# A change to a kernel

A Trainium2 kernel in Tile for eight cores. Each change is traced through the code before it is run; then its result is given, and at the end why.

## The inputs

From the reference program:

~~~python
kernel_name = 'mk_conv_seq_d4_conv_nchw512_2cd87b'
~~~

The reference program's inputs, by name, type and shape, before any split over the cores:

~~~text
x: bfloat16 [4, 512, 32, 32]
L0_conv_Wp: bfloat16 [1536, 512]
L0_conv_bp: bfloat16 [1536]
L0_conv_Wo: bfloat16 [512, 512]
L0_conv_bo: bfloat16 [512]
L1_conv_wq: bfloat16 [64, 512]
L1_conv_bq: bfloat16 [64]
L1_conv_wk: bfloat16 [64, 512]
L1_conv_bk: bfloat16 [64]
L1_conv_wv: bfloat16 [512, 512]
L1_conv_bv: bfloat16 [512]
L1_conv_gamma: bfloat16 [1]
L2_conv_norm_w: bfloat16 [512]
L2_conv_w_qkv: bfloat16 [1536, 512]
L2_conv_b_qkv: bfloat16 [1536]
L2_conv_w_proj: bfloat16 [512, 512]
L2_conv_b_proj: bfloat16 [512]
L3_conv_norm_w: bfloat16 [512]
L3_conv_norm_b: bfloat16 [512]
L3_conv_qkv_w: bfloat16 [1536, 512]
L3_conv_qkv_b: bfloat16 [1536]
L3_conv_proj_w: bfloat16 [512, 512]
L3_conv_proj_b: bfloat16 [512]
~~~

## The kernel

This version passes the check below. Parts that the changes do not touch are left out, as marked.

~~~python
import math
from concourse import bass, mybir
from concourse.masks import make_identity
from concourse.replica_groups import get_cc_xor_peer_info
F32 = mybir.dt.float32
BF = mybir.dt.bfloat16
AF = mybir.ActivationFunctionType
ALU = mybir.AluOpType
AX = mybir.AxisListType
POOL = mybir.EngineType.Pool
SP = mybir.EngineType.SP
PE = mybir.EngineType.PE
ACT = mybir.EngineType.Activation
DVE = mybir.EngineType.DVE
NARM = 512
ds = bass.ds
def input_shard_spec():
    return {}
def _bits(m):
    return bin(m).count("1")
def safe_path(tc, ins, outs):
    nc = tc.nc
    V, S, G, T = nc.vector, nc.scalar, nc.gpsimd, nc.tensor
    mm = T.matmul
# ... lines 25 to 30 left out
    ):
        def bank(shape, dt=F32):
            return psM.tile(shape, dt, name="smm")
        ident = cp.tile([128, 128], BF, name="sident")
        make_identity(nc, ident[:])
        ones = cp.tile([128, 128], BF, name="sones")
        V.memset(ones[:], 1.0)
        mean_c = cp.tile([128, 128], BF, name="smean")
        V.memset(mean_c[:], 1.0 / 512)
        eps = cp.tile([128, 1], F32, name="seps")
        V.memset(eps[:], 1e-5)
        gmat = cp.tile([128, 128], F32, name="sgmat")
# ... lines 43 to 45 left out
        G.affine_select(out=gmat[:], in_=gmat[:], compare_op=ALU.is_ge, fill=0.0, base=15,
                        pattern=[[16, 8], [0, 16]], channel_multiplier=-1)
        def transposed(src, n, blocks, dst, p=128):
            pt = bank([128, blocks, n], BF)
            for b in range(blocks):
                T.transpose(pt[:, b, :], src(b), ident[0:n, 0:n])
            V.tensor_copy(dst, pt[:])
        def weight(name, rows):
            dst = cp.tile([128, 4, rows], BF, name="s" + name)
            for i in range(0, rows, 128):
                n = min(128, rows - i)
                nat = wp.tile([128, 512], BF, name="snat")
                ld(out=nat[0:n, :], in_=ins[name][i:i + n, :])
                transposed(lambda b: nat[0:n, b * 128:(b + 1) * 128], n, 4, dst[:, :, i:i + n])
            return dst
        def column(name, n, p=128):
            row = wp.tile([24, 128], BF, name="srow")
            ld(out=row[0:n, 0:p], in_=ins[name][:].rearrange("(a p) -> a p", p=p))
            pt = bank([p, n], BF)
            T.transpose(pt[:], row[0:n, 0:p], ident[0:n, 0:n])
            dst = cp.tile([p, n], F32, name="s" + name)
            V.tensor_copy(dst[:], pt[:])
            return dst
        def spread(name, lo, n, p=128):
            dst = cp.tile([p, n], BF, name="s" + name + "_s")
            ld(out=dst[:], in_=ins[name][lo:lo + n].partition_broadcast(p))
            return dst
# ... lines 73 to 82 left out
        gam = spread("L1_conv_gamma", 0, 1)
        def project(w, cols, src, half, n=128):
            ps = bank([n, 512])
            for b in range(4):
                mm(ps[:], lhsT=w[:, b, cols], rhs=src[:, b, half * 512:(half + 1) * 512], start=b == 0, stop=b == 3)
            return ps
        def tokens(src, nt, w, n):
            ps = bank([128, n])
            for b in range(4):
                mm(ps[:], lhsT=src[:, b, nt * 128:(nt + 1) * 128], rhs=w(b), start=b == 0, stop=b == 3)
            return ps
        def attend(q, k, v, n, dv, sc, dst):
            for qt in range(8):
                s = psS.tile([128, 1024], F32, name="ss")
# ... lines 97 to 100 left out
                mx = wp.tile([128, 1], F32, name="smx")
                V.tensor_reduce(mx[:], s[:], axis=AX.X, op=ALU.max)
                V.tensor_scalar_mul(mx[:], mx[:], -sc)
                p = wp.tile([128, 1024], BF, name="sp")
                den = wp.tile([128, 1], F32, name="sden")
                S.activation(p[:], s[:], AF.Exp, scale=sc, bias=mx[:], accum_out=den[:])
                V.reciprocal(den[:], den[:])
                pT = wp.tile([128, 8, 128], BF, name="spT")
# ... lines 109 to 114 left out
        def softplus(dst, src, bias, per_row, shape):
            x = wp.tile([128, 512], F32, name="sx")[0:shape[0], 0:shape[1]]
            e = wp.tile([128, 512], F32, name="se")[0:shape[0], 0:shape[1]]
            t = wp.tile([128, 512], F32, name="st")[0:shape[0], 0:shape[1]]
# ... lines 119 to 131 left out
        with tc.For_i(0, 4) as bi:
            xa = cp.tile([128, 4, 1024], BF, name="sxa")
            xb = cp.tile([128, 4, 1024], BF, name="sxb")
            xn = cp.tile([128, 4, 1024], BF, name="sxn")
            q = cp.tile([128, 4, 1024], BF, name="sq")
            k = cp.tile([128, 4, 1024], BF, name="sk")
            v = cp.tile([128, 8, 512], BF, name="sv")
            att = cp.tile([128, 8, 512], BF, name="satt")
            attT = cp.tile([128, 4, 1024], BF, name="sattT")
            ld(out=xa[:], in_=xr[:, ds(bi, 1), :, :].rearrange("p b t n -> p (b t) n"))
            def residual(w, bias, src, dst):
                for nt in range(8):
                    transposed(lambda b: att[:, nt, b * 128:(b + 1) * 128], 128, 4, attT[:, :, nt * 128:(nt + 1) * 128])
                for o in range(4):
                    for half in range(2):
                        hs = slice(half * 512, (half + 1) * 512)
                        ps = project(w, slice(o * 128, (o + 1) * 128), attT, half)
                        V.scalar_tensor_tensor(dst[:, o, hs], ps[:], bias[:, o:o + 1], src[:, o, hs], op0=ALU.add, op1=ALU.add)
# ... lines 150 to 162 left out
            kf = cp.tile([128, 8, 64], BF, name="skf")
# ... lines 164 to 171 left out
            kv = cp.tile([64, 512], BF, name="skv")
# ... lines 173 to 176 left out
            ksum = cp.tile([64, 1], F32, name="sksum")
            V.tensor_copy(ksum[:], pk[:])
            kden = cp.tile([64, 64], BF, name="skden")
            V.tensor_scalar(kden[:], ones[0:64, 0:64], ksum[:], 1e-6, op0=ALU.mult, op1=ALU.add)
            qf = cp.tile([64, 1024], BF, name="sqf")
            for half in range(2):
# ... lines 183 to 187 left out
                rd = wp.tile([64, 512], F32, name="srd")
                V.reciprocal(rd[:], pd[:])
                V.tensor_tensor(qf[:, hs], qf[:, hs], rd[:], op=ALU.mult)
            gt = cp.tile([128, 8], F32, name="sgt")
# ... lines 192 to 201 left out
            for half in range(2):
# ... lines 203 to 212 left out
                r = wp.tile([128, 512], F32, name="sr")
                S.activation(r[:], ps[:], AF.Ln, bias=eps[:])
                S.activation(r[:], r[:], AF.Exp, scale=-0.5)
                for b in range(4):
                    V.scalar_tensor_tensor(xn[:, b, hs], xn[:, b, hs], n2[:, b:b + 1], r[:], op0=ALU.mult, op1=ALU.mult)
            def qkv(w, bias, bias_r):
                for t, dst in ((0, q), (1, k)):
                    for o in range(4):
                        for half in range(2):
                            ps = project(w, slice(t * 512 + o * 128, t * 512 + (o + 1) * 128), xn, half)
                            V.tensor_scalar_add(dst[:, o, half * 512:(half + 1) * 512], ps[:], bias[:, 4 * t + o:4 * t + o + 1])
                for nt in range(8):
                    ps = tokens(xn, nt, lambda b: w[:, b, 1024:1536], 512)
                    V.tensor_tensor(v[:, nt, :], ps[:], bias_r[:], op=ALU.add)
# ... lines 227 to 229 left out
            st = cp.tile([128, 4, 2], F32, name="sst")
# ... lines 231 to 235 left out
            gs = cp.tile([128, 4, 2], F32, name="sgs")
            V.tensor_copy(gs[:], pg[:])
            ga = cp.tile([128, 2, 4], F32, name="sga")
# ... lines 239 to 253 left out
def kernel(tc, ins, outs):
    nc = tc.nc
    pid = nc.partition_id()
# ... lines 257 to 259 left out
    V, S, G, T = nc.vector, nc.scalar, nc.gpsimd, nc.tensor
    mm = T.matmul
    def after(ins, earlier):
        tc.add_manual_dep(ins.ins, earlier.ins.name, mybir.DependencyInfo(
            mybir.DependencyClass.NoSync, mybir.DependencyReason.DATA), reason="issue order")
        return ins
    def vec1(name):
        return ins[name][:]
    with tc.sbuf_pool(name="flags", bufs=1) as fp:
        flags = fp.tile([128, 8], F32, name="flags")
        V.memset(flags[:], 1.0)
        cnt = fp.tile([1, 1], mybir.dt.int32, name="cnt")
# ... lines 272 to 277 left out
        ):
            S.preload_act_table_set("natural_log_exp_and_others")
            rs_r = cp.tile([128, 2, 512], BF, name="rs_r")
            sx_r = cp.tile([128, 8], F32, name="sx_r")
            kx_r = cp.tile([128, 4, 64], BF, name="kx_r")
            sk_r = cp.tile([64, 1], F32, name="sk_r")
            AB = cp.tile([128, 8, 10, 64], BF, name="AB")
            x2_r = cp.tile([128, 4, 512], BF, name="x2_r")
            rk_r = cp.tile([128, 8], F32, name="rk_r")
            u_r = cp.tile([128, 4, 512], BF, name="u_r")
            x3_r = cp.tile([128, 4, 512], BF, name="x3_r")
            st_r = cp.tile([128, 4, 2], F32, name="st_r")
            r3_r = cp.tile([128, 4, 2, 256], BF, name="r3_r")
            fin = cp.tile([128, 4, 7, 2, 256], BF, name="fin")
# ... lines 292 to 294 left out
            x_own = cp.tile([128, 4, 512], BF, name="x_own")
            x_oth = cp.tile([128, 4, 512], BF, name="x_oth", tag="xo")
            wn0 = cp.tile([128, 6, 512], BF, name="wn0", tag="wn")
# ... lines 298 to 301 left out
            vq = cp.tile([2, 128], BF, name="vq")
# ... lines 303 to 306 left out
            woT = cp.tile([128, 4, 512], BF, name="woT", tag="woT")
            wqkT = cp.tile([128, 4, 128], BF, name="wqkT")
            wvT = cp.tile([128, 4, 512], BF, name="wvT", tag="wvT")
            w3T = cp.tile([128, 4, 6, 128], BF, name="w3T")
            wp3T = cp.tile([128, 4, 256], BF, name="wp3T")
# ... lines 312 to 320 left out
            for k, g_ in ((0, par), (1, oth)):
                ldT(out=wp3T[:, 2 * k:2 * k + 2, :], in_=ins["L3_conv_proj_w"][ds(par * 256, 256), ds(g_ * 256, 256)])
            with tc.collective(replica_groups=[list(range(8))], shared_outs=shared, sems=35) as cc:
                sem_i = [0]
                def next_sem():
                    sem_i[0] += 1
                    return cc.sems[sem_i[0] - 1]
                sent = next_sem()
                n_sent = [0]
                def pair_send(pairs, local=False):
                    sem = next_sem()
                    n_sent[0] += 16 * len(pairs) * local
                    for arm in tc.SwitchCoreId([POOL], n=NARM):
                        pi = get_cc_xor_peer_info(arm.logical, 1, node_id_4=arm.node_id_4)
                        for d, s in pairs:
                            cc.remote_dma(d, s, remote_sem=sem, local_sem=sent if local else None, pid=pi.peer_pid,
                                          routing_id=pi.peer_routing_id, dma_engine_mask=pi.peer_dma_mask)
                    cc.wait_inc(sem, 16 * len(pairs), acquire=[d for d, _ in pairs])
                ident = cp.tile([128, 128], BF, name="ident")
                make_identity(nc, ident[:])
                ones_c = cp.tile([128, 128], BF, name="ones_c")
                V.memset(ones_c[:], 1.0 / 512)
                ones_b = cp.tile([128, 128], BF, name="ones_b")
                V.memset(ones_b[:], 1.0)
                gmat = cp.tile([128, 128], F32, name="gmat")
# ... lines 346 to 350 left out
                warm = psP.tile([128, 512], F32, name="pp")
                for _ in range(36):
                    mm(warm[:, 0:128], lhsT=ones_b[:], rhs=ones_b[:], start=True, stop=True)
                vt = cp.tile([64, 128], BF, name="vt")
                V.memset(vt[:], 0.0)
                V_BO, V_BV0, V_BQ1, V_W2, V_BQ2, V_BV2, V_BP2, V_W3, V_B3, V_BQ3, V_BV3, V_BP3 = (
                    0, 4, 8, 9, 13, 17, 21, 25, 29, 33, 35, 39)
                def vrow(r0, src, n):
                    ld(out=vt[r0:r0 + n, :], in_=src)
                def rows(name):
                    return vec1(name).rearrange("(a p) -> a p", p=128)
# ... lines 362 to 377 left out
                w2q = cp.tile([128, 4, 512], BF, name="w2q", tag="w2q")
                w2v = cp.tile([128, 4, 512], BF, name="w2v", tag="w2v")
                w2ks = cp.tile([128, 4, 64], BF, name="w2ks")
                wps = cp.tile([64, 512], BF, name="wps")
                wbs = cp.tile([128, 64], BF, name="wbs")
# ... lines 383 to 388 left out
                bkr = cp.tile([128, 64], BF, name="bkr")
                G.memset(bkr[:], 0.0)
                ld(out=bkr[0:1, :], in_=vec1("L1_conv_bk").rearrange("(a p) -> a p", a=1))
                bv1 = cp.tile([64, 512], BF, name="bv1")
                ld(out=bv1[:], in_=vec1("L1_conv_bv").partition_broadcast(64))
                gam = cp.tile([128, 1], BF, name="gam")
                ld(out=gam[:], in_=vec1("L1_conv_gamma").partition_broadcast(128))
                def bank(shape, dt=F32, pool=psM):
                    return pool.tile(shape, dt, name="mm" if pool is psM else "pp")
                def keep(n, last):
                    pw = bank([128, 512], F32, psP)
                    for _ in range(n):
                        last = after(mm(pw[:], lhsT=ones_b[:], rhs=woT[:, 0, :], start=True, stop=True), last)
                def transpose4(src_blocks, pool=psM):
                    pt = bank([128, 4, 128], BF, pool)
                    for i, s in enumerate(src_blocks):
                        T.transpose(pt[:, i, :], s, ident[:])
                    return pt
                wT0 = cp.tile([128, 4, 3, 4, 64], BF, name="wT0", tag="wT")
                qT = [cp.tile([128, 2, 512], BF, name=f"qT{j}", tag=f"q{j}") for j in range(2)]
                kT = [cp.tile([128, 2, 512], BF, name=f"kT{j}", tag=f"k{j}") for j in range(2)]
                v_sb = cp.tile([128, 8, 4, 65], BF, name="v_sb", tag="v")
                V.memset(v_sb[:, :, :, 64:65], 1.0)
                onef = cp.tile([128, 1], F32, name="onef")
                V.memset(onef[:], 1.0)
                vec = cp.tile([128, 64], F32, name="vec")
                vecb = cp.tile([128, 64], BF, name="vecb")
                vqc = cp.tile([128, 2], F32, name="vqc")
                xh = [x_own, x_oth]
                def wt0_tile(i):
                    pt = transpose4([wn0[:, i, b * 128:(b + 1) * 128] for b in range(4)], psP if i > 2 else psM)
                    for s in range(2):
                        h, t = divmod(2 * i + s, 3)
                        V.tensor_copy(wT0[:, :, t, h, :], pt[:, :, s * 64:(s + 1) * 64])
                def l0_qk(j, t, half):
                    ps = bank([128, 512])
                    for b in range(4):
                        mm(ps[:], lhsT=wT0[:, b, t, 2 * j:2 * j + 2, :], rhs=xh[half][:, b, :], start=b == 0, stop=b == 3)
                    if t == 0:
                        V.tensor_scalar_add(qT[j][:, half, :], ps[:], vqc[:, j:j + 1])
                    else:
                        V.tensor_copy(kT[j][:, half, :], ps[:])
                def l0_v(nt):
                    ps = bank([128, 256])
                    half, o = divmod(nt, 4)
                    for b in range(4):
                        mm(ps[:], lhsT=xh[half][:, b, o * 128:(o + 1) * 128], rhs=wT0[:, b, 2, :, :], start=b == 0, stop=b == 3)
                    V.tensor_copy(v_sb[:, nt, :, 0:64], ps[:].rearrange("p (h d) -> p h d", h=4))
# ... lines 437 to 441 left out
                den0 = cp.tile([128, 8, 4], F32, name="den0")
                rs_s = cp.tile([128, 2, 512], BF, name="rs_s", tag="rs")
                rs_o = cp.tile([128, 2, 512], BF, name="rs_o", tag="ro")
                def l0_scores(j, half):
                    pT = wp.tile([128, 8, 2, 512], BF, name="pT", bufs=3)
                    for kt in range(8):
                        s = psS.tile([128, 2, 512], F32, name="s")
                        kh, ko = divmod(kt, 4)
                        for h in range(2):
                            hs = slice(h * 64, (h + 1) * 64)
                            mm(s[:, h, :], lhsT=kT[j][hs, kh, ko * 128:(ko + 1) * 128], rhs=qT[j][hs, half, :], start=True, stop=True)
                        S.activation(pT[:, kt, :, :], s[:], AF.Exp, scale=0.125)
                    return pT
                def l0_av(j, half, pT):
                    rq = wp.tile([128, 4, 128], BF, name="rq")
                    for h in range(2):
# ... lines 458 to 463 left out
                        V.tensor_copy(den0[:, k, :], av[:, :, 64])
                        rec = wp.tile([128, 4], F32, name="rec")
                        V.reciprocal(rec[:], den0[:, k, :])
                        V.tensor_tensor(rq[:, :, h * 64:(h + 1) * 64], av[:, :, 0:64],
                                        rec[:].unsqueeze(2).to_broadcast([128, 4, 64]), op=ALU.mult)
                    pt = transpose4([rq[:, qt, :] for qt in range(4)])
                    dst = rs_s if half else rs_o
                    V.tensor_copy(dst[:, j, :], pt[:].rearrange("p a b -> p (a b)"))
                    if half:
# ... lines 473 to 490 left out
                ab = cp.tile([128, 10, 64], BF, name="ab")
                G.memset(ab[:, 8:10, :], 0.0)
                wpsT = cp.tile([128, 4, 64], BF, name="wpsT")
# ... lines 494 to 517 left out
                cc.remote_dma_broadcast_einops(AB[:].rearrange("p r t f -> p r (t f)"), ab[:].rearrange("p t f -> p (t f)"),
                                               remote_sem=sem, repeat="R p f -> S p R f")
                cc.wait_inc(sem, 16, acquire=[AB[:]])
                A = cp.tile([128, 4, 8, 64], BF, name="A", tag="w2v")
                kor = cp.tile([1, 2, 8, 64], BF, name="kor")
# ... lines 523 to 529 left out
                am = cp.tile([128, 4], F32, name="am")
# ... lines 531 to 535 left out
                bo = cp.tile([128, 4], F32, name="bo")
# ... lines 537 to 546 left out
                kb = cp.tile([128, 4], BF, name="kb")
                ob = cp.tile([128, 4], F32, name="ob")
# ... lines 549 to 552 left out
                km = cp.tile([128, 1], F32, name="km")
# ... lines 554 to 556 left out
                x1 = cp.tile([128, 4, 512], BF, name="x1", tag="x1")
                sx = cp.tile([128, 8], F32, name="sx")
                xT = cp.tile([128, 4, 512], BF, name="xT", tag="sq")
                chunks = [(0, rs_o[:, 0, :]), (2, rs_r[:, 0, :]), (3, rs_r[:, 1, :]), (1, rs_o[:, 1, :])]
                px = [psS.tile([128, 2, 512], F32, name="s") for _ in range(2)]
# ... lines 562 to 579 left out
                mx1 = wp.tile([128, 4, 256], BF, name="mx1", bufs=1)
                V.tensor_tensor(mx1[:], x1[:, :, 0:256], x1[:, :, 256:512], op=ALU.max)
                kf = cp.tile([128, 4, 64], BF, name="kf")
# ... lines 583 to 588 left out
                qfb = cp.tile([64, 512], BF, name="qfb")
                psq = psS.tile([128, 2, 512], F32, name="s")
                for b in range(4):
                    mm(psq[0:64, 0, :], lhsT=wqkT[:, b, 0:64], rhs=x1[:, b, :], start=b == 0, stop=b == 3)
                qe = wp.tile([128, 512], F32, name="tt")[0:64]
# ... lines 594 to 596 left out
                spk = cp.tile([128, 512], F32, name="spk", tag="rb")[:, 0:256]
# ... lines 598 to 615 left out
                kfx = cp.tile([128, 4, 64], BF, name="kfx")
# ... lines 617 to 621 left out
                sk = cp.tile([64, 1], F32, name="sk")
# ... lines 623 to 629 left out
                skf = cp.tile([64, 1], F32, name="skf")
                V.tensor_tensor(skf[:], sk[:], sk_r[:], op=ALU.add)
                skb = cp.tile([64, 64], BF, name="skb")
# ... lines 633 to 640 left out
                kv = cp.tile([64, 512], BF, name="kv")
                V.scalar_tensor_tensor(kv[:], bv1[:], skf[:], pkv[:], op0=ALU.mult, op1=ALU.add)
                rn = cp.tile([128, 512], F32, name="rn", tag="rb")[0:64]
                S.activation(rn, psd[:], AF.Ln)
                S.activation(rn, rn, AF.Exp, scale=-1.0)
                qn = cp.tile([64, 512], BF, name="qn")
                V.tensor_tensor(qn[:], qfb[:], rn, op=ALU.mult)
                gt = cp.tile([128, 12], F32, name="gt")
# ... lines 649 to 651 left out
                gg = cp.tile([128, 4], F32, name="gg")
                V.tensor_scalar_mul(gg[:], gt[:, 8:12], gam[:])
                x2 = cp.tile([128, 6, 512], BF, name="x2", tag="wn")[:, 0:4, :]
# ... lines 655 to 662 left out
                pb = cp.tile([128, 2], F32, name="pb")
                V.tensor_tensor(pb[:], pbp[:], vec[:, V_BP3:V_BP3 + 2], op=ALU.add)
                eps2 = cp.tile([128, 1], F32, name="eps2")
                V.memset(eps2[:], 1e-5)
                sc2 = 512.0 ** -0.5
                sq = cp.tile([128, 4, 512], BF, name="sq", tag="sq")
                psm, psb = bank([128, 512]), bank([128, 512])
                pair_send([(x2_r[:], x2)])
                u_o = cp.tile([128, 4, 512], BF, name="u_o", tag="w2q")
                ups = [psS.tile([128, 2, 512], F32, name="s") for _ in range(2)]
# ... lines 673 to 680 left out
                rb = cp.tile([128, 512], F32, name="rb", tag="rb")
# ... lines 682 to 692 left out
                rbx = wp.tile([1, 2, 512], BF, name="rbx", tag="mx1", bufs=1)
# ... lines 694 to 696 left out
                rt = cp.tile([128, 4], F32, name="rt")
                rk = cp.tile([128, 8], F32, name="rk")
                def l2_rt():
                    for nt in range(4):
                        for n, t_ in enumerate((rbh, rbl)):
                            mm(pst[:, nt:nt + 1], lhsT=t_[:, nt * 128:(nt + 1) * 128], rhs=ones_b[0:1, 0:1], start=n == 0, stop=n == 1)
                    V.tensor_copy(rt[:], pst[:, 0:4])
                    V.tensor_scalar_mul(rk[:, 0:4], rt[:], sc2)
                    V.tensor_tensor(rk[:, 4:8], pst[:, 4:8], rk[:, 0:4], op=ALU.mult)
                    pair_send([(rk_r[:], rk[:])])
                g = cp.tile([128, 4, 512], BF, name="g", tag="x1")
# ... lines 708 to 717 left out
                p2 = wp.tile([128, 8, 2, 512], BF, name="pT", bufs=3)[:, :, 0, :]
                pa = cp.tile([128, 4, 512], BF, name="pa", tag="sq")
                for kt in range(8):
                    kx_, rk_, o = (x2, rk, kt) if kt < 4 else (x2_r, rk_r, kt - 4)
                    s = psS.tile([128, 2, 512], F32, name="s")
# ... lines 723 to 730 left out
                den2 = wp.tile([1, 512], F32, name="den2", tag="mx1", bufs=1)
# ... lines 732 to 734 left out
                rden = cp.tile([128, 512], F32, name="rden", tag="rb")
# ... lines 736 to 738 left out
                gs = cp.tile([128, 4, 2], F32, name="gs")
                gv = cp.tile([128, 4], F32, name="gv")
                ga = cp.tile([128, 4, 2], F32, name="ga")
                x3 = cp.tile([128, 4, 512], BF, name="x3", tag="xo")
                st = cp.tile([128, 4, 2], F32, name="st")
                xn = [cp.tile([128, 2, 512], BF, name=f"xn{b}", tag=f"xn{b}") for b in range(4)]
                sqj = cp.tile([128, 2, 512], BF, name="sqj", tag="rs")[:, 0]
                def l2_mm(o, kts):
                    for kt in kts:
                        ut, k = (u_o, kt) if kt < 4 else (u_r, kt - 4)
                        mm(l2_ps[o][:], lhsT=ut[:, k, o * 128:(o + 1) * 128], rhs=p2[:, kt, :], start=kt == 0, stop=kt == 7)
                def l2_tt(o):
                    tt[o] = wp.tile([128, 512], F32, name="tt")
                    V.tensor_tensor(tt[o][:], l2_ps[o][:], rden[:], op=ALU.mult)
                def l2_x3(o):
                    V.scalar_tensor_tensor(x3[:, o, :], tt[o][:], ob[:, o:o + 1], x2[:, o, :], op0=ALU.add, op1=ALU.add,
                                           accum_out=st[:, o, 0:1])
                    S.activation(sqj, x3[:, o, :], AF.Square, accum_out=st[:, o, 1:2])
                    pair_send([(st_r[:, o, :], st[:, o, :]), (x3_r[:, o, :], x3[:, o, :])])
                def gn_sums(b0, b1):
                    ps = psg[:, b0:b1, :]
                    mm(ps, lhsT=gmat[:], rhs=st[:, b0:b1, :], start=True, stop=False)
                    mm(ps, lhsT=gmat[:], rhs=st_r[:, b0:b1, :], start=False, stop=True)
                def gn_rstd(b0, b1):
                    V.tensor_scalar_mul(gs[:, b0:b1, :], psg[:, b0:b1, :], -1.0)
                    V.tensor_tensor(gv[:, b0:b1], gs[:, b0:b1, 0], gs[:, b0:b1, 0], op=ALU.mult)
                    V.tensor_tensor(gv[:, b0:b1], gv[:, b0:b1], gs[:, b0:b1, 1], op=ALU.add)
                    S.activation(gv[:, b0:b1], gv[:, b0:b1], AF.Ln, scale=-1.0, bias=eps2[:])
                    S.activation(gv[:, b0:b1], gv[:, b0:b1], AF.Exp, scale=-0.5)
                def gn_scale(b0, b1):
                    G.tensor_tensor(ga[:, b0:b1, 0], gv[:, b0:b1], vec[:, V_W3 + b0:V_W3 + b1], op=ALU.mult)
                    G.tensor_tensor(ga[:, b0:b1, 1], gs[:, b0:b1, 0], ga[:, b0:b1, 0], op=ALU.mult)
                    G.tensor_tensor(ga[:, b0:b1, 1], ga[:, b0:b1, 1], vec[:, V_B3 + b0:V_B3 + b1], op=ALU.add)
                def xn_own(b):
                    V.tensor_scalar(xn[b][:, ds(par, 1), :], x3[:, b, :].unsqueeze(1), ga[:, b, 0:1], ga[:, b, 1:2], op0=ALU.mult, op1=ALU.add)
                def xn_peer(b, act):
                    if act:
                        S.activation(xn[b][:, ds(oth, 1), :], x3_r[:, b, :].unsqueeze(1), AF.Identity, scale=ga[:, b, 0:1], bias=ga[:, b, 1:2])
                    else:
                        V.tensor_scalar(xn[b][:, ds(oth, 1), :], x3_r[:, b, :].unsqueeze(1), ga[:, b, 0:1], ga[:, b, 1:2], op0=ALU.mult, op1=ALU.add)
                q3 = [cp.tile([128, 2, 512], BF, name=f"q3{h}", tag=f"q{h}") for h in range(2)]
                k3 = [cp.tile([128, 2, 512], BF, name=f"k3{h}", tag=f"k{h}") for h in range(2)]
                v3 = cp.tile([128, 8, 2, 129], BF, name="v3", tag="v")
                V.memset(v3[:, :, :, 128:129], 1.0)
                def l3_qk(tiles, bs):
                    for b in bs:
                        for ps, cols in tiles:
                            for k, (h, t, half) in enumerate(cols):
                                mm(ps[:, k, :], lhsT=w3T[:, b, 2 * t + h, :], rhs=xn[b][:, half, :], start=b == 0, stop=b == 3)
                def l3_q_out(ps, half):
                    V.tensor_scalar_add(q3[0][:, half, :], ps[:, 0, :], vec[:, V_BQ3:V_BQ3 + 1])
                    S.activation(q3[1][:, half, :], ps[:, 1, :], AF.Identity, bias=vec[:, V_BQ3 + 1:V_BQ3 + 2])
                v_ins = []
                def l3_v(nt):
                    half, o = divmod(nt, 4)
                    ps = bank([128, 2, 128])
                    for b in range(4):
                        mm(ps[:], lhsT=xn[b][:, half, o * 128:(o + 1) * 128], rhs=w3T[:, b, 4:6, :], start=b == 0, stop=b == 3)
                    v_ins.append(V.tensor_copy(v3[:, nt, :, 0:128], ps[:]))
                den3 = cp.tile([128, 8, 2], F32, name="den3")
                r3_o = cp.tile([128, 4, 2, 256], BF, name="r3_o", tag="woT")
                fo = cp.tile([128, 4, 2, 256], BF, name="fo", tag="wvT")
                sc3 = 1.0 / math.sqrt(128.0)
                out = outs[0][:, :, :, :].rearrange("b (t p) h w -> p b t (h w)", p=128)
                def l3_scores(c, pT):
                    half, o = divmod(c, 2)
                    qs = slice(o * 256, (o + 1) * 256)
                    for kk in range(4):
                        s = psS.tile([128, 2, 2, 256], F32, name="s")
                        for u in range(2):
                            kh, ko = divmod(2 * kk + u, 4)
                            for h in range(2):
                                mm(s[:, u, h, :], lhsT=k3[h][:, kh, ko * 128:(ko + 1) * 128], rhs=q3[h][:, half, qs], start=True, stop=True)
                        S.activation(pT[:, 2 * kk:2 * kk + 2, :, qs], s[:], AF.Exp, scale=sc3)
                r3_ins = {}
                def av_mm(c, h):
                    av = bank([128, 2, 129])
                    pT = pT3[c // 2]
                    for q in range(2):
                        qs = slice((c % 2 * 2 + q) * 128, (c % 2 * 2 + q + 1) * 128)
                        for kt in range(8):
                            mm(av[:, q, :], lhsT=pT[:, kt, h, qs], rhs=v3[:, kt, h, :], start=kt == 0, stop=kt == 7)
                    rq = wp.tile([128, 2, 128], BF, name="rq3")
                    dd = den3[:, c * 2 + h, :]
                    V.tensor_copy(dd, av[:, :, 128])
                    rec = wp.tile([128, 2], F32, name="rec3")
                    V.reciprocal(rec[:], dd)
                    V.tensor_tensor(rq[:], av[:, :, 0:128], rec[:].unsqueeze(2).to_broadcast([128, 2, 128]), op=ALU.mult)
                    return rq
                def av_tr(c, h, rq):
                    pt = bank([128, 2, 128], BF, psP)
                    for q in range(2):
                        T.transpose(pt[:, q, :], rq[:, q, :], ident[:])
                    r3_ins[c] = (S.copy if c > 1 else V.tensor_copy)(r3_o[:, c, h, :], pt[:].rearrange("p a b -> p (a b)"))
                    if h:
                        pair_send([(r3_r[:, c], r3_o[:, c])], True)
                def out_mm(c, ps, ws):
                    for o in range(2):
                        for w in ws:
                            mm(ps[:, o, :], lhsT=wp3T[:, w, o * 128:(o + 1) * 128], rhs=(r3_o if w < 2 else r3_r)[:, c, w % 2, :],
                               start=w == 0, stop=w == 3)
                def out_add(c, ps):
                    for o in range(2):
                        V.scalar_tensor_tensor(fo[:, c, o, :], ps[:, o, :], pb[:, o:o + 1],
                                               xres[:, o, c // 2, c % 2 * 256:(c % 2 + 1) * 256], op0=ALU.add, op1=ALU.add)
                def out_send(c):
                    fsem[c] = [next_sem() for _ in range(4)]
                    for arm in tc.SwitchCoreId([POOL], n=NARM):
                        r = arm.logical % 8
                        if r:
                            pi = get_cc_xor_peer_info(arm.logical, r, node_id_4=arm.node_id_4)
                            cc.remote_dma(fin[:, c, r - 1], fo[:, c], remote_sem=fsem[c][r // 2], local_sem=sent, pid=pi.peer_pid,
                                          routing_id=pi.peer_routing_id, dma_engine_mask=pi.peer_dma_mask)
                def out_store(c, pieces, earlier=None):
                    for arm in tc.SwitchCoreId([POOL, SP], n=NARM):
                        if arm.logical % 8 == 0:
                            cols = slice(c * 256, (c + 1) * 256)
                            for b in pieces:
                                if b < 0:
                                    s_ = nc.sync.dma_start(out=out[:, 0, 0:2, cols], in_=fo[:, c])
                                else:
                                    rs = [r for r in (2 * b, 2 * b + 1) if r]
                                    inc = sum(_bits(get_cc_xor_peer_info(arm.logical + r, r, node_id_4=arm.node_id_4).peer_dma_mask) for r in rs)
                                    cc.wait_inc(fsem[c][b], inc, acquire=[fin[:, c, r - 1] for r in rs])
                                    s_ = nc.sync.dma_start(out=out[:, b, 4 - 2 * len(rs):4, cols],
                                                           in_=fin[:, c, rs[0] - 1:rs[-1]].rearrange("p r o n -> p (r o) n"))
                                if earlier is not None:
                                    tc.add_manual_dep(s_.ins, earlier.ins.name, mybir.DependencyInfo(
                                        mybir.DependencyClass.Sync, mybir.DependencyReason.DATA), reason="exchange first")
                def l3_av(c):
                    for h in range(2):
                        av_tr(c, h, av_mm(c, h))
                def l3_out(c):
                    ps = bank([128, 2, 256])
                    out_mm(c, ps, range(4))
                    out_add(c, ps)
                    out_send(c)
                fsem = [None] * 4
                psg = bank([128, 4, 2], F32, psP)
                l2_ps = [None] * 4
                with tc.manual_schedule(engines={PE, ACT, DVE}):
# ... lines 880 to 904 left out
                    kps = [(psS.tile([128, 2, 512], F32, name="s"), [(h, 1, g_) for g_ in range(2)]) for h in range(2)]
                    qps = [bank([128, 512]) for _ in range(2)]
                    def l3_kq(b):
                        l3_qk(kps, (b,))
                        for h in range(2):
                            mm(qps[h][:], lhsT=w3T[:, b, h, :], rhs=xn[b][:, 0, :], start=b == 0, stop=b == 3)
# ... lines 911 to 924 left out
                pT3 = [wp.tile([128, 8, 2, 512], BF, name="pT", bufs=3) for _ in range(2)]
                l3_scores(0, pT3[0])
                xres = cp.tile([128, 2, 2, 512], BF, name="xres", tag="x1")
# ... lines 928 to 932 left out
                qps = psS.tile([128, 2, 512], F32, name="s")
# ... lines 934 to 939 left out
                out_store(0, (-1, 0, 1, 2, 3))
                l3_scores(3, pT3[1])
                l3_out(1)
                rng = cp.tile([128, 8], F32, name="rng")
# ... lines 944 to 949 left out
                with tc.manual_schedule(engines={PE, ACT, DVE}):
# ... lines 951 to 953 left out
                    a = av_mm(3, 0)
                    av_tr(2, 1, b_)
                    b_ = av_mm(3, 1)
                    av_tr(3, 0, a)
# ... lines 958 to 970 left out
                    ps2 = bank([128, 2, 256])
                    out_mm(2, ps2, range(4))
                    av_tr(3, 1, b_)
                    out_add(2, ps2)
                    out_send(2)
                    ps3 = [bank([128, 256]) for _ in range(2)]
                    for o in range(2):
                        for w in range(4):
                            mm(ps3[o][:], lhsT=wp3T[:, w, o * 128:(o + 1) * 128], rhs=(r3_o if w < 2 else r3_r)[:, 3, w % 2, :],
                               start=w == 0, stop=w == 3)
                            if o and w == 1:
                                mm(ps3[1][:], lhsT=ident[:], rhs=xres[:, 1, 1, 256:512], start=False, stop=False)
                    V.scalar_tensor_tensor(fo[:, 3, 0, :], ps3[0][:], pb[:, 0:1], xres[:, 0, 1, 256:512], op0=ALU.add, op1=ALU.add)
                    S.activation(fo[:, 3, 1, :], ps3[1][:], AF.Identity, bias=pb[:, 1:2])
                    out_send(3)
                out_store(1, (-1, 0))
                out_store(1, (1, 2, 3))
                out_store(2, (-1, 1, 0, 2, 3))
                out_store(3, (-1, 1, 0, 2, 3))
                for arm in tc.SwitchCoreId([POOL], n=NARM):
                    r = arm.logical % 8
                    to_0 = _bits(get_cc_xor_peer_info(arm.logical, r, node_id_4=arm.node_id_4).peer_dma_mask) if r else 0
                    cc.wait_inc(sent, n_sent[0] + 5 * to_0, acquire_for_writing=[r3_o[:], fo[:], flags[:, 7:8]], block_collective=True)
                    if r == 0:
                        inc = sum(_bits(get_cc_xor_peer_info(arm.logical + r, r, node_id_4=arm.node_id_4).peer_dma_mask) for r in range(1, 8))
                        cc.wait_inc(gsem, inc, acquire=[flags[:, 0:7]])
                fmin = cp.tile([128, 1], F32, name="fmin")
# ... lines 998 to 1005 left out
~~~

## The check

Each version is built for the chip and then run in the instruction-level simulator with its race detector on. The run must end, and the outputs must be finite and agree with the reference within bounds. A version can fail by a data race, a semaphore race, a deadlock, NaN or inf, wrong values, a read of memory that it has not written, or a refusal by the build. The simulator fills memory that was never written with NaN and refuses most reads of bytes that still belong to an earlier tile. Tile gives a tile its slot at its first write; tiles of one tag take their slots in the order in which the code first writes them, while other ready work may be reordered; a deadlock over slots is found when the kernel is built.

## Change 1, to the kernel above

~~~diff
--- before.py
+++ after.py
@@ -320,7 +320,7 @@
                     in_=ins["L3_conv_qkv_w"][ds(par * 256 + t * 512, 256), :])
             for k, g_ in ((0, par), (1, oth)):
                 ldT(out=wp3T[:, 2 * k:2 * k + 2, :], in_=ins["L3_conv_proj_w"][ds(par * 256, 256), ds(g_ * 256, 256)])
-            with tc.collective(replica_groups=[list(range(8))], shared_outs=shared, sems=35) as cc:
+            with tc.collective(replica_groups=[list(range(8))], shared_outs=shared, sems=28) as cc:
                 sem_i = [0]
                 def next_sem():
                     sem_i[0] += 1
@@ -461,11 +461,11 @@
                                 mm(av[:, qt, :], lhsT=pT[:, kt, h, qt * 128:(qt + 1) * 128], rhs=v_sb[:, kt, 2 * j + h, :],
                                    start=kt == 0, stop=kt == 7)
                         k = (j * 2 + half) * 2 + h
-                        V.tensor_copy(den0[:, k, :], av[:, :, 64])
                         rec = wp.tile([128, 4], F32, name="rec")
-                        V.reciprocal(rec[:], den0[:, k, :])
+                        V.reciprocal(rec[:], av[:, :, 64])
                         V.tensor_tensor(rq[:, :, h * 64:(h + 1) * 64], av[:, :, 0:64],
                                         rec[:].unsqueeze(2).to_broadcast([128, 4, 64]), op=ALU.mult)
+                        V.tensor_copy(den0[:, k, :], av[:, :, 64])
                     pt = transpose4([rq[:, qt, :] for qt in range(4)])
                     dst = rs_s if half else rs_o
                     V.tensor_copy(dst[:, j, :], pt[:].rearrange("p a b -> p (a b)"))
@@ -810,26 +810,38 @@
                             for h in range(2):
                                 mm(s[:, u, h, :], lhsT=k3[h][:, kh, ko * 128:(ko + 1) * 128], rhs=q3[h][:, half, qs], start=True, stop=True)
                         S.activation(pT[:, 2 * kk:2 * kk + 2, :, qs], s[:], AF.Exp, scale=sc3)
-                r3_ins = {}
+                def av_scaled(av, k):
+                    rq = wp.tile([128, 2, 128], BF, name="rq3")
+                    rec = wp.tile([128, 2], F32, name="rec3")
+                    V.reciprocal(rec[:], av[:, :, 128])
+                    V.tensor_tensor(rq[:], av[:, :, 0:128], rec[:].unsqueeze(2).to_broadcast([128, 2, 128]), op=ALU.mult)
+                    V.tensor_copy(den3[:, k, :], av[:, :, 128])
+                    return rq
                 def av_mm(c, h):
                     av = bank([128, 2, 129])
-                    pT = pT3[c // 2]
                     for q in range(2):
                         qs = slice((c % 2 * 2 + q) * 128, (c % 2 * 2 + q + 1) * 128)
                         for kt in range(8):
-                            mm(av[:, q, :], lhsT=pT[:, kt, h, qs], rhs=v3[:, kt, h, :], start=kt == 0, stop=kt == 7)
-                    rq = wp.tile([128, 2, 128], BF, name="rq3")
-                    dd = den3[:, c * 2 + h, :]
-                    V.tensor_copy(dd, av[:, :, 128])
-                    rec = wp.tile([128, 2], F32, name="rec3")
-                    V.reciprocal(rec[:], dd)
-                    V.tensor_tensor(rq[:], av[:, :, 0:128], rec[:].unsqueeze(2).to_broadcast([128, 2, 128]), op=ALU.mult)
-                    return rq
+                            mm(av[:, q, :], lhsT=pT3[c // 2][:, kt, h, qs], rhs=v3[:, kt, h, :], start=kt == 0, stop=kt == 7)
+                    return av_scaled(av, c * 2 + h)
+                def last_mm(q):
+                    av = bank([128, 2, 129])
+                    for h in range(2):
+                        for kt in range(8):
+                            mm(av[:, h, :], lhsT=pT3[1][:, kt, h, 256 + q * 128:384 + q * 128], rhs=v3[:, kt, h, :], start=kt == 0, stop=kt == 7)
+                    return av_scaled(av, 6 + q)
+                def last_tr(q, rq):
+                    pt = bank([128, 2, 128], BF, psP)
+                    for h in range(2):
+                        T.transpose(pt[:, h, :], rq[:, h, :], ident[:])
+                    qs = slice(q * 128, (q + 1) * 128)
+                    S.copy(r3_o[:, 3, :, qs], pt[:])
+                    pair_send([(r3_r[:, 3, :, qs], r3_o[:, 3, :, qs])], True)
                 def av_tr(c, h, rq):
                     pt = bank([128, 2, 128], BF, psP)
                     for q in range(2):
                         T.transpose(pt[:, q, :], rq[:, q, :], ident[:])
-                    r3_ins[c] = (S.copy if c > 1 else V.tensor_copy)(r3_o[:, c, h, :], pt[:].rearrange("p a b -> p (a b)"))
+                    (S.copy if c > 1 else V.tensor_copy)(r3_o[:, c, h, :], pt[:].rearrange("p a b -> p (a b)"))
                     if h:
                         pair_send([(r3_r[:, c], r3_o[:, c])], True)
                 def out_mm(c, ps, ws):
@@ -841,30 +853,30 @@
                     for o in range(2):
                         V.scalar_tensor_tensor(fo[:, c, o, :], ps[:, o, :], pb[:, o:o + 1],
                                                xres[:, o, c // 2, c % 2 * 256:(c % 2 + 1) * 256], op0=ALU.add, op1=ALU.add)
-                def out_send(c):
-                    fsem[c] = [next_sem() for _ in range(4)]
+                groups = [(range(1, 8),)] * 2 + [((1, 2, 3), (4, 5), (6, 7))] * 2
+                fsem = [None] * 4
+                def out_send(c, cols=slice(0, 256)):
+                    if fsem[c] is None:
+                        fsem[c] = [next_sem() for _ in groups[c]]
                     for arm in tc.SwitchCoreId([POOL], n=NARM):
                         r = arm.logical % 8
                         if r:
                             pi = get_cc_xor_peer_info(arm.logical, r, node_id_4=arm.node_id_4)
-                            cc.remote_dma(fin[:, c, r - 1], fo[:, c], remote_sem=fsem[c][r // 2], local_sem=sent, pid=pi.peer_pid,
+                            k = [r in g_ for g_ in groups[c]].index(True)
+                            cc.remote_dma(fin[:, c, r - 1, :, cols], fo[:, c, :, cols], remote_sem=fsem[c][k], local_sem=sent, pid=pi.peer_pid,
                                           routing_id=pi.peer_routing_id, dma_engine_mask=pi.peer_dma_mask)
-                def out_store(c, pieces, earlier=None):
+                def out_store(c, sends=1):
                     for arm in tc.SwitchCoreId([POOL, SP], n=NARM):
                         if arm.logical % 8 == 0:
                             cols = slice(c * 256, (c + 1) * 256)
-                            for b in pieces:
-                                if b < 0:
-                                    s_ = nc.sync.dma_start(out=out[:, 0, 0:2, cols], in_=fo[:, c])
-                                else:
-                                    rs = [r for r in (2 * b, 2 * b + 1) if r]
-                                    inc = sum(_bits(get_cc_xor_peer_info(arm.logical + r, r, node_id_4=arm.node_id_4).peer_dma_mask) for r in rs)
-                                    cc.wait_inc(fsem[c][b], inc, acquire=[fin[:, c, r - 1] for r in rs])
-                                    s_ = nc.sync.dma_start(out=out[:, b, 4 - 2 * len(rs):4, cols],
-                                                           in_=fin[:, c, rs[0] - 1:rs[-1]].rearrange("p r o n -> p (r o) n"))
-                                if earlier is not None:
-                                    tc.add_manual_dep(s_.ins, earlier.ins.name, mybir.DependencyInfo(
-                                        mybir.DependencyClass.Sync, mybir.DependencyReason.DATA), reason="exchange first")
+                            nc.sync.dma_start(out=out[:, 0, 0:2, cols], in_=fo[:, c])
+                            for k, rs in enumerate(groups[c]):
+                                inc = sum(_bits(get_cc_xor_peer_info(arm.logical + r, r, node_id_4=arm.node_id_4).peer_dma_mask) for r in rs)
+                                cc.wait_inc(fsem[c][k], inc * sends, acquire=[fin[:, c, r - 1] for r in rs])
+                                for b in sorted({r // 2 for r in rs}):
+                                    lo = max(2 * b, 1)
+                                    nc.sync.dma_start(out=out[:, b, (2 if b == 0 else 0):4, cols],
+                                                      in_=fin[:, c, lo - 1:2 * b + 1].rearrange("p r o n -> p (r o) n"))
                 def l3_av(c):
                     for h in range(2):
                         av_tr(c, h, av_mm(c, h))
@@ -873,7 +885,6 @@
                     out_mm(c, ps, range(4))
                     out_add(c, ps)
                     out_send(c)
-                fsem = [None] * 4
                 psg = bank([128, 4, 2], F32, psP)
                 l2_ps = [None] * 4
                 with tc.manual_schedule(engines={PE, ACT, DVE}):
@@ -937,7 +948,7 @@
                 l3_scores(2, pT3[1])
                 l3_av(1)
                 l3_out(0)
-                out_store(0, (-1, 0, 1, 2, 3))
+                out_store(0)
                 l3_scores(3, pT3[1])
                 l3_out(1)
                 rng = cp.tile([128, 8], F32, name="rng")
@@ -951,10 +962,31 @@
                     a = av_mm(2, 0)
                     b_ = av_mm(2, 1)
                     av_tr(2, 0, a)
-                    a = av_mm(3, 0)
+                    a = last_mm(0)
                     av_tr(2, 1, b_)
-                    b_ = av_mm(3, 1)
-                    av_tr(3, 0, a)
+                    b_ = last_mm(1)
+                    last_tr(0, a)
+                    def proj(ps, c, o, cols, ws):
+                        for w in ws:
+                            mm(ps, lhsT=wp3T[:, w, o * 128:(o + 1) * 128], rhs=(r3_o if w < 2 else r3_r)[:, c, w % 2, cols],
+                               start=w == 0, stop=w == 3)
+                            if o and w == 0:
+                                lo = c % 2 * 256
+                                mm(ps, lhsT=ident[:], rhs=xres[:, 1, c // 2, lo + cols.start:lo + cols.stop], start=False, stop=False)
+                    def proj_out(ps, c, cols):
+                        lo = c % 2 * 256
+                        S.activation(fo[:, c, 1, cols], ps[1], AF.Identity, bias=pb[:, 1:2])
+                        V.scalar_tensor_tensor(fo[:, c, 0, cols], ps[0], pb[:, 0:1],
+                                               xres[:, 0, c // 2, lo + cols.start:lo + cols.stop], op0=ALU.add, op1=ALU.add)
+                        out_send(c, cols)
+                    halves = [slice(0, 128), slice(128, 256)]
+                    full = slice(0, 256)
+                    pst_ = [psS.tile([128, 2, 512], F32, name="s") for _ in range(2)]
+                    ps2 = [bank([128, 256]) for _ in range(2)]
+                    ps3 = [[pst_[q][:, o, 0:128] for o in range(2)] for q in range(2)]
+                    proj(ps2[1][:], 2, 1, full, range(4))
+                    last_tr(1, b_)
+                    proj(ps2[0][:], 2, 0, full, range(4))
                     V.tensor_reduce(rng[:, 2:3], den3[:], axis=AX.XY, op=ALU.min)
                     V.tensor_reduce(rng[:, 7:8], den3[:], axis=AX.XY, op=ALU.max)
                     V.tensor_scalar(rng[:, 0:3], rng[:, 0:3], 1e-18, None, op0=ALU.is_ge)
@@ -968,32 +1000,29 @@
                             pi = get_cc_xor_peer_info(arm.logical, r, node_id_4=arm.node_id_4)
                             cc.remote_dma(flags[:, r - 1:r], flags[:, 7:8], remote_sem=gsem, local_sem=sent, pid=pi.peer_pid,
                                           routing_id=pi.peer_routing_id, dma_engine_mask=pi.peer_dma_mask)
-                    ps2 = bank([128, 2, 256])
-                    out_mm(2, ps2, range(4))
-                    av_tr(3, 1, b_)
-                    out_add(2, ps2)
-                    out_send(2)
-                    ps3 = [bank([128, 256]) for _ in range(2)]
-                    for o in range(2):
-                        for w in range(4):
-                            mm(ps3[o][:], lhsT=wp3T[:, w, o * 128:(o + 1) * 128], rhs=(r3_o if w < 2 else r3_r)[:, 3, w % 2, :],
-                               start=w == 0, stop=w == 3)
-                            if o and w == 1:
-                                mm(ps3[1][:], lhsT=ident[:], rhs=xres[:, 1, 1, 256:512], start=False, stop=False)
-                    V.scalar_tensor_tensor(fo[:, 3, 0, :], ps3[0][:], pb[:, 0:1], xres[:, 0, 1, 256:512], op0=ALU.add, op1=ALU.add)
-                    S.activation(fo[:, 3, 1, :], ps3[1][:], AF.Identity, bias=pb[:, 1:2])
-                    out_send(3)
-                out_store(1, (-1, 0))
-                out_store(1, (1, 2, 3))
-                out_store(2, (-1, 1, 0, 2, 3))
-                out_store(3, (-1, 1, 0, 2, 3))
+                    proj_out([p_[:] for p_ in ps2], 2, full)
+                    for q in range(2):
+                        for o in range(2):
+                            proj(ps3[q][o], 3, o, halves[q], range(2))
+                    pw = bank([128, 512], F32, psP)
+                    for q in range(2):
+                        for _ in range(2):
+                            mm(pw[:], lhsT=ones_b[:], rhs=x2[:, 0, :], start=True, stop=True)
+                        for o in range(2):
+                            proj(ps3[q][o], 3, o, halves[q], range(2, 4))
+                    for q in range(2):
+                        proj_out(ps3[q], 3, halves[q])
+                for arm in tc.SwitchCoreId([POOL], n=NARM):
+                    if arm.logical % 8 == 0:
+                        inc = sum(_bits(get_cc_xor_peer_info(arm.logical + r, r, node_id_4=arm.node_id_4).peer_dma_mask) for r in range(1, 8))
+                        cc.wait_inc(gsem, inc, acquire=[flags[:, 0:7]])
+                out_store(1)
+                out_store(2)
+                out_store(3, 2)
                 for arm in tc.SwitchCoreId([POOL], n=NARM):
                     r = arm.logical % 8
                     to_0 = _bits(get_cc_xor_peer_info(arm.logical, r, node_id_4=arm.node_id_4).peer_dma_mask) if r else 0
-                    cc.wait_inc(sent, n_sent[0] + 5 * to_0, acquire_for_writing=[r3_o[:], fo[:], flags[:, 7:8]], block_collective=True)
-                    if r == 0:
-                        inc = sum(_bits(get_cc_xor_peer_info(arm.logical + r, r, node_id_4=arm.node_id_4).peer_dma_mask) for r in range(1, 8))
-                        cc.wait_inc(gsem, inc, acquire=[flags[:, 0:7]])
+                    cc.wait_inc(sent, n_sent[0] + 6 * to_0, acquire_for_writing=[r3_o[:], fo[:], flags[:, 7:8]], block_collective=True)
                 fmin = cp.tile([128, 1], F32, name="fmin")
                 V.tensor_reduce(fmin[:], flags[:], axis=AX.X, op=ALU.min)
                 pc = bank([1, 1])
~~~

### Trace

1. The diff, hunk by hunk.
 - `sems=35` becomes `sems=28`.
 - `l0_av`: the reciprocal reads `av[:, :, 64]` in PSUM; the copy to `den0` moves behind the multiply.
 - `av_scaled`, `last_mm`, `last_tr`: new; chunk 3 is done by query half q instead of by head. `r3_ins` goes. Tags `mm`, `pp`, `rq3`, `rec3`; buffers `den3`, `r3_o`, `r3_r`.
 - `groups`, `out_send`, `out_store`: fewer semaphores, column halves, a `sends` factor; `earlier` goes.
 - `fsem = [None] * 4` moves up; `out_store(0)` takes no pieces.
 - Last manual block: `proj`, `proj_out`, `ps2` as two banks, `ps3` inside two `psS` tiles, filler matmuls into `pw`.
 - End: the `gsem` wait moves before the stores; `5 * to_0` becomes `6 * to_0`.

2. Does the pool of 28 semaphores suffice? Formerly `fsem` took 4 × 4 = 16. Now `groups` gives 1 + 1 + 3 + 3 = 8, and `if fsem[c] is None` makes the second send of chunk 3 reuse its three. Chunk 3's single `pair_send` becomes two, one more `next_sem()`. The net is −8 + 1 = −7, and 35 − 7 = 28. The other calls, some in left-out lines, are unchanged, so 28 covers whatever 35 covered.

3. Is `sent` awaited with the right total? `n_sent[0] += 16 * len(pairs) * local` now runs for chunks 0, 1, 2 and twice for 3: 80 instead of 64, and the variable holds it. A nonzero core sends outputs for chunks 0, 1, 2, 3 left, 3 right, and one flag: six transfers, each adding its mask's bits. `6 * to_0` agrees. On core 0 `to_0` is 0 and no output is sent. The total is reached only when all have finished, so no subset can meet it.

4. Can a wait on `fsem` pass early? Chunk 0: seven senders share `fsem[0][0]`, and `inc` sums r = 1..7. Chunk 2: r = 3 finds group 0, r = 4 group 1, r = 7 group 2; each wait sums the same members. Chunk 3: every member posts twice, and `out_store(3, 2)` waits for `inc * 2`. Every wait asks for the full sum of everything ever posted there. The Trainium skill's DMA page warns that two DMAs in flight on one semaphore make partial counts ambiguous; only the full count is used here, so that ambiguity closes.

5. Do the stores address the right pieces? Chunk 0: b = 0 has `lo` = 1, `fin[:, 0, 0:1]`, out rows 2:4; b = 1 has `lo` = 2, slots 1:3, rows 0:4; b = 3 has `lo` = 6, slots 5:7. For group (1, 2, 3), b is 0 and 1, using slots 0, 1 and 2, all just acquired. (4, 5) gives b = 2, slots 3:5. (6, 7) gives slots 5:7. Shapes match: one slot yields two rows, two yield four.

6. Early reads in `av_scaled`. On VectorE, `reciprocal` takes one PSUM input, and the multiply takes `av` from PSUM with `rec` from SBUF. The PSUM page allows one PSUM tensor input, so both are legal. `rec` is written by the preceding VectorE operation; the pipeline gives no visibility by itself, but Tile tracks that RAW dependency and emits its semaphore. The same holds in `l0_av`, whose `av` matmuls are partly left out. Every `den3` row is still written: 0..5 by `c * 2 + h`, then 6 and 7. Rows 6 and 7 now mix heads, but the printed reductions are min and max over all, which do not care.

7. Is the new order of chunk 3 numerically the same? The old slice for c = 3, q = 0 was (2 + 0) × 128 = 256:384; `256 + q * 128:384 + q * 128` gives that, and 384:512 for q = 1. Row h of `rq` holds one head's 128 queries; its transpose lands in `pt[:, h, :]`, and `S.copy` puts it at `r3_o[:, 3, h, qs]`. Both sides of the copy are [128, 2, 128]. The two `av` groups share a bank, 2 × 129 × 4 = 1032 bytes, but run one after the other: the second `start` clears bits, not finished data.

8. Do the halves of `r3_r` race? Each send targets `r3_r[:, 3, :, qs]` with its own semaphore and acquires the same slice. The second half's remote write touches columns 128:256, while the first projection reads 0:128. The bytes are disjoint, and reads of 128:256 follow the second acquire.

9. The projection groups. `ps3[q][o]` is `pst_[q][:, o, 0:128]`; one o spans 512 × 4 = 2048 bytes, a full bank. The four open groups thus own four banks, so a `start` in one cannot clear another. First pass, q = 0, o = 1: w = 0 starts, the identity adds `xres[:, 1, 1, 256:384]`, w = 1 adds. Later w = 2 and 3 add and stop. `pw` lies in another tile. For chunk 2, `lo` = 0 and columns 0:256 of `xres[..., 1, ...]` are used; this is the old residual. With o = 0 the residual is added once by VectorE; with o = 1 once by the identity.

10. Bank conflicts in `proj_out`? ScalarE reads `ps[1]`, VectorE `ps[0]`. For chunk 2 they are separate tiles, for chunk 3 separate banks. TensorE by then works in other banks, or is ordered by Tile's dependencies.

11. Do slots form a cycle? `mm` order: av(2,0), av(2,1), last 0, last 1, `ps2[1]`, `ps2[0]`. Two slots suffice: `ps2[1]` follows last 0, whose final reader is its `den3` copy; `ps2[0]` follows last 1, and TensorE reaches it after `last_tr(1)`. VectorE's three reads of last 1 stand before `rng` and need nothing from `ps2`. `rq3` at depth two: last 0 is written after `av_tr(2, 0)` has read, last 1 after `av_tr(2, 1)`. `pst_` reuses score tiles read by earlier Exps. `pw` follows transpose tiles that ScalarE copies in order. No cycle appears.

12. Across cores: `proj(ps2[1], ...)` waits for the peer's chunk 2 in front of `last_tr(1)`. The peer sends chunk 2 from `av_tr(2, 1)`, earlier on its own streams, so neither waits for a later act of the other. The moved `gsem` wait stands after all sends in the code; flags depend on each core's own `den3`, and nothing there needs core 0's stores. It acquires `flags[:, 0:7]` before `fmin`, and the `block_collective` wait now comes last.

13. Filler operand: `x2[:, 0, :]` lives under tag `wn`. The printed takers of it are `wn0` and `x2`, so it is still held and written. A left-out user of `wn`, `r3_ins` or `earlier` cannot be excluded; no printed one remains.

14. Weighing: every count (28, 80 + 6, doubled chunk 3) and every bank closes. The riskiest new access is core 0's read of chunk 3's `fin`, posted in two halves on shared semaphores; `cc.wait_inc(fsem[c][k], inc * sends, ...)` closes it. The remaining doubt lies in unseen lines. The forecast is a pass.

Verdict before the run: it passes the check (chance of passing: 82 in 100).

### Result

The version was refused by the build.

~~~text
AssertionError: expected contiguous dims after the partition dim: ap=[[2048, 128], [256, 2], [1, 128]]
~~~

## Trying a fix

The assertion lists [step, count] pairs: 128 partitions of 2048 elements, then 2 blocks stepping 256, then only 128 elements. That is `r3_r[:, 3, :, qs]` and also `r3_o[:, 3, :, qs]`: both tiles hold 4 × 2 × 256 = 2048 elements per partition, and `qs` keeps half of each 256. The new `pair_send` in `last_tr` hands this to `cc.remote_dma`, which wants one contiguous run per partition. The old `r3_o[:, c]` was a run of 512. `out_send(3, halves[q])` makes the same slip with `fo[:, c, :, cols]` and `fin[:, c, r - 1, :, cols]`. A repair needs contiguous pieces and matching totals. Splitting each half by its middle index gives runs of 128 and leaves layouts, copies and matmuls alone. Chunk 3 then posts four times per sender, and `sent` gains 3 + 4 + 1 = 8 masks.

~~~diff
--- before.py
+++ after.py
@@ -837,5 +837,5 @@
                     qs = slice(q * 128, (q + 1) * 128)
                     S.copy(r3_o[:, 3, :, qs], pt[:])
-                    pair_send([(r3_r[:, 3, :, qs], r3_o[:, 3, :, qs])], True)
+                    pair_send([(r3_r[:, 3, h, qs], r3_o[:, 3, h, qs]) for h in range(2)], True)
                 def av_tr(c, h, rq):
                     pt = bank([128, 2, 128], BF, psP)
@@ -864,6 +864,7 @@
                             pi = get_cc_xor_peer_info(arm.logical, r, node_id_4=arm.node_id_4)
                             k = [r in g_ for g_ in groups[c]].index(True)
-                            cc.remote_dma(fin[:, c, r - 1, :, cols], fo[:, c, :, cols], remote_sem=fsem[c][k], local_sem=sent, pid=pi.peer_pid,
-                                          routing_id=pi.peer_routing_id, dma_engine_mask=pi.peer_dma_mask)
+                            for o in ((slice(0, 2),) if cols.stop - cols.start == 256 else range(2)):
+                                cc.remote_dma(fin[:, c, r - 1, o, cols], fo[:, c, o, cols], remote_sem=fsem[c][k], local_sem=sent, pid=pi.peer_pid,
+                                              routing_id=pi.peer_routing_id, dma_engine_mask=pi.peer_dma_mask)
                 def out_store(c, sends=1):
                     for arm in tc.SwitchCoreId([POOL, SP], n=NARM):
@@ -1019,9 +1020,9 @@
                 out_store(1)
                 out_store(2)
-                out_store(3, 2)
+                out_store(3, 4)
                 for arm in tc.SwitchCoreId([POOL], n=NARM):
                     r = arm.logical % 8
                     to_0 = _bits(get_cc_xor_peer_info(arm.logical, r, node_id_4=arm.node_id_4).peer_dma_mask) if r else 0
-                    cc.wait_inc(sent, n_sent[0] + 6 * to_0, acquire_for_writing=[r3_o[:], fo[:], flags[:, 7:8]], block_collective=True)
+                    cc.wait_inc(sent, n_sent[0] + 8 * to_0, acquire_for_writing=[r3_o[:], fo[:], flags[:, 7:8]], block_collective=True)
                 fmin = cp.tile([128, 1], F32, name="fmin")
                 V.tensor_reduce(fmin[:], flags[:], axis=AX.X, op=ALU.min)
~~~

Every half is now sent as runs of 128 elements, and full chunks keep their contiguous 512. `pair_send` derives 32 per half and adds 64 to `n_sent` for chunk 3, giving 112; the output waits use `inc * 4` and `8 * to_0`. No semaphore is added, so 28 stands. The new risk is a miscounted total or a limit on queued transfers; beyond that, the build stopped early and may have hidden a slot or race fault. A pass is more likely than not. Chance of passing: 73 in 100.

The patched version passed the check.

The run confirms that pieces without a gap are accepted and that the totals with `inc * 4` and `8 * to_0` agree, in the check only, as the patched version was not run on a chip. The patch cures the fault for the check. It keeps the query halves but doubles chunk 3's transfers, each now 256 bytes per partition. A different layout of chunk 3 was another place to mend. No hunk was tested alone.

## Why change 1 failed

The deciding rule comes from the message: an SBUF operand of `cc.remote_dma` must be contiguous in every dimension after the partition dimension. It concerns the send and not the engine's write: `S.copy` in `last_tr` writes the same gapped slice and still passes in the patched version. Before the change whole chunks were sent, such as `r3_o[:, c]` and `fo[:, c]`, and these have no gap.

On a chip. The build refuses this version, so no program exists and nothing reaches a chip.

The trace in hindsight. Step 8 visited the lines and asked only whether the halves race: "The bytes are disjoint". It assumed that a half-column slice is a legal operand of `cc.remote_dma`. Step 7 likewise passed the copy, on matching shapes, and never followed the result into the send. Step 4 counted the two posts for chunk 3 without looking at the form of `fo[:, c, :, cols]`. Step 14 put the remaining doubt in unseen lines, while the refused slices stand in the printed diff.

Every send of the earlier kernel that is shown, such as `r3_r[:, c]`, `fo[:, c]`, `x3_r[:, o, :]` and `flags[:, 7:8]`, is one run per partition. The new slices are the first shown with a gap. That difference was visible, though the rule itself is stated only by the message.

Step 11's "Two slots suffice" and "`rq3` at depth two" give pool depths that the printed lines do not show; the patched version passed, so no deadlock over slots was found. The counts in steps 2 and 3 recount correctly for change 1. The 28 semaphores also serve the patched version, while its send totals are larger because each half goes out in two pieces.

To carry over. When a change slices a `cc.remote_dma` operand, write out the [step, count] pairs of both operands: in an SBUF operand, after the partition dimension, each step of a dimension with a count above 1 must equal the number of elements that the dimensions inside it cover. A step of 256 over a run of 128 is refused here. If the sends are split to avoid that, recount the remote and local totals.
